# A change to a kernel

A Trainium2 kernel in raw Bass. Each change is traced through the code before it is run; then its result is given, and at the end why.

## The inputs

From the reference program:

~~~python
kernel_name = 'mk_xattn_ffn_d4_seqx_r8_5fcd25'
~~~

The reference program's inputs, by name, type and shape:

~~~text
x: float32 [8, 100, 128]
ctx_1024: float32 [8, 1444, 128]
mask_BxS2_bk0: bool [8, 1444]
mask_BxSxS2_if1: int32 [8, 100, 1444]
L0_xattn_Wq: float32 [128, 128]
L0_xattn_bq: float32 [128]
L0_xattn_Wkv: float32 [256, 128]
L0_xattn_bkv: float32 [256]
L0_xattn_gq: float32 [16, 8]
L0_xattn_gk: float32 [16, 8]
L0_xattn_Wo: float32 [128, 128]
L0_xattn_bo: float32 [128]
L0_ffn_gate_w: float32 [8, 128]
L0_ffn_w13_weight: float32 [8, 512, 128]
L0_ffn_w2_weight: float32 [8, 128, 256]
L1_xattn_Wq: float32 [128, 1024]
L1_xattn_Wk: float32 [128, 1024]
L1_xattn_Wv: float32 [128, 1024]
L1_xattn_Wo: float32 [1024, 128]
L1_ffn_Wq: float32 [128, 2560]
L1_ffn_Wkv: float32 [128, 5120]
L1_ffn_Ws: float32 [128, 40]
L1_ffn_Wd: float32 [128, 40]
L1_ffn_Wo: float32 [64, 640]
L2_xattn_Wq: float32 [128, 128]
L2_xattn_bq: float32 [128]
L2_xattn_Wk: float32 [128, 128]
L2_xattn_bk: float32 [128]
L2_xattn_Wv: float32 [128, 128]
L2_xattn_bv: float32 [128]
L2_xattn_Wo: float32 [128, 128]
L2_xattn_bo: float32 [128]
L2_ffn_gate_w: float32 [16, 128]
L2_ffn_w1: float32 [16, 128, 64]
L2_ffn_w3: float32 [16, 128, 64]
L2_ffn_w2: float32 [16, 64, 128]
L3_xattn_Wq: float32 [128, 128]
L3_xattn_bq: float32 [128]
L3_xattn_Wk: float32 [128, 128]
L3_xattn_bk: float32 [128]
L3_xattn_Wv: float32 [128, 128]
L3_xattn_bv: float32 [128]
L3_xattn_Wo: float32 [128, 128]
L3_xattn_bo: float32 [128]
L3_ffn_w_gate: float32 [128, 8]
L3_ffn_c_fc: float32 [8, 128, 384]
L3_ffn_c_proj: float32 [8, 192, 128]
~~~

## The kernel

This version passes the check below. Parts that the changes do not touch are left out, as marked.

~~~python
from contextlib import ExitStack
import concourse.bass as bass
from concourse import mybir
F32 = mybir.dt.float32
BF16 = mybir.dt.bfloat16
I32 = mybir.dt.int32
U8 = mybir.dt.uint8
ALU = mybir.AluOpType
ACT = mybir.ActivationFunctionType
AX = mybir.AxisListType.X
B = 8
T = 100
D = 128
S = 1444
H = 16
CT = 12
CW = 128
SP_ = CT * CW
NCH = 3
CH = 482
KN = NCH * CH
PAIRS = H // 2
DH = 8
GROUPS = 4
GH = H // GROUPS
GW = GH * T
VW = DH + 1
PARTS = 3
K_SEQ = (0, 1, 2, 0, 1, 0)
STACK = 6 * 16
BIAS_ROW = STACK
ROWS = BIAS_ROW + 3
PAD_ROW = 64
NEG = -float(2 ** 30)
LOWEST = -3.0e38
P_SLOTS = 8
SMALL = (0, 2, 3)
SLOTS = 4 * B
STEPS = GROUPS * CT
LEAD = 4
AHEAD = GH * NCH + LEAD
END = 1 << 30
MOE = {0: (8, 16, 8), 2: (16, 8, 4), 3: (8, 12, 6)}
CAPACITY = 512
SH, SE, SD, SK = 8, 5, 64, 3
SQ = SH * SE * SD
Z_HEADS = 5
def layer(s):
    return s // B
def elem(s):
    return s % B
KEYS_AT = {16: (15, 9, (1, 3, 5)), 17: (15, 40, (1, 7, 9)), 18: (16, 14, (1, 3, 5)), 19: (17, 0, (1, 3, 5))}
def key_lane(t):
    slot, first, _ = KEYS_AT.get(t, (t - 2, 0, None))
    return STEPS * slot + first
def key_steps(t):
    return (1, 2, 4) if t < 2 else KEYS_AT.get(t, (0, 0, (1, 4, 7)))[2]
def key_banks(t):
    return (6, 7, 6) if t < 2 else (6, 6, 6)
def norm_steps(t):
    return (14, 14, 16) if t < 2 else (16, 18, 20)
def side_at(t):
    return STEPS * (t - 1) if t else -2 * STEPS
def value_steps(t):
    return (24, 25, 26, 27) if t in (2 * B, 2 * B + 1) else (13, 16, 18, 20)
def value_banks(t):
    return (6, 7, 6, 7) if t in (2 * B, 2 * B + 1) else (6, 7, 7, 7)
def context_in(t):
    return ("ctxT_in2" if t == 2 * B + 1 else f"ctxT_in{t % 2}"), t
KEYED = [t for t in range(SLOTS) if layer(t) != 1]
def last_values(s):
    return "values", s, GROUPS - 1, CT - 1 if layer(s) == 1 else 2
UPS = {0: ((24, 6), (27, 7), (29, 6), (32, 7), (34, 6), (37, 7), (42, 7), (44, 6)),
       2: ((24, 6), (27, 7), (30, 6), (33, 7)),
       3: ((24, 6), (27, 7), (29, 6), (32, 7), (37, 6), (37, 7))}
DOWNS = {0: ((39, 6), (50, 7)), 2: ((36, 6), (39, 7), (41, 6), (44, 7)), 3: ((43, 6), (43, 7), (46, 6), (46, 7))}
HM = 6
def pieces(l, up, down):
    return sorted([(at + up, "up", i) for i, (at, _) in enumerate(UPS[l])] +
                  [(at + down, "down", k) for k, (at, _) in enumerate(DOWNS[l])])
def down_units(l):
    if l == 0:
        return [(4 * k + 3, [(e, [(2 * e, 0, 128), (2 * e + 1, 0, 128)]) for e in range(4 * k, 4 * k + 4)])
                for k in (0, 1)]
    if l == 2:
        return [(2 * k + 1, [(2 * m + s, [(m, 64 * s, 64)]) for m in range(4 * k, 4 * k + 4)])
                for k in (0, 1) for s in (0, 1)]
    return [(3 * k + 2, [(2 * m + s, [(3 * m + 2 * s, 0, 128), (3 * m + 1, 64 * s, 64)]) for m in (2 * k, 2 * k + 1)])
            for k in (0, 1) for s in (0, 1)]
LIFTED = (0, 1, 2, 3, 7, 17, 18, 19, 20, 21, 31, 40, 41, 42, 43, 44, 45, 46, 47)
def on_vector(s, k):
    return layer(s) == 1 and k not in LIFTED
class Marks:
    def __init__(self, nc, ctx, known):
        self.nc, self.ctx, self.known = nc, ctx, known
        self.sems, self.count, self.mark, self.unit = {}, {}, {}, {}
        self.units = {6: 0, 7: 0}
    def sem(self, name):
        if name not in self.sems:
            self.sems[name] = self.ctx.enter_context(self.nc.semaphore(name))
        return self.sems[name]
    def result(self):
        return dict(self.mark), dict(self.unit)
    def did(self, name, *key, by=1):
        self.count[name] = self.count.get(name, 0) + by
        self.mark[(name,) + key] = self.count[name]
        return self.sem(name), by
    def seen(self, name, *key):
        return self.sem(name), self.known[0][(name,) + key] if self.known else 1
    def so_far(self, name):
        return self.sem(name), self.count[name]
    def take(self, bank, *key):
        n = self.units[bank]
        self.units[bank] = n + 1
        self.unit[key] = (bank, n + 1)
        return n
    def filled(self, *key):
        return self.sem(f"fill{self.unit[key][0]}"), 1
    def full(self, *key):
        bank, n = self.known[1][key] if self.known else (6, 1)
        return self.sem(f"fill{bank}"), n
    def emptied(self, *key):
        bank, n = self.known[1][key] if self.known else (6, 1)
        return self.sem(f"read{bank}"), 1
    def empty(self, *key):
        bank, n = self.known[1][key] if self.known else (6, 1)
        return self.sem(f"read{bank}"), n
    def bank_of(self, *key):
        return self.known[1][key][0] if self.known else 6
def lane(jobs):
    for base, job in jobs:
        for at in job:
            yield base + at
class Weave:
    def __init__(self, *lanes):
        self.lanes = [[-END, g] for g in lanes]
    def run(self, step):
        for one in self.lanes:
            while one[0] <= step:
                one[0] = next(one[1], END)
def build(nc, a, known):
    with ExitStack() as ctx:
        st = Marks(nc, ctx, known)
        did, seen, so_far = st.did, st.seen, st.so_far
        filled, full, emptied, empty = st.filled, st.full, st.emptied, st.empty
        def sb(name, shape, dt=F32):
            return ctx.enter_context(nc.sbuf_tensor(name, shape, dt))
        ident = sb("ident", [128, 128])
        identb = sb("identb", [128, 128], BF16)
# ... lines 150 to 154 left out
        before = sb("before", [128, 128])
# ... lines 156 to 164 left out
        qt_odd = sb("qt_odd", [128, H * T])
# ... lines 166 to 191 left out
        KS = sb("KS", [128, PAIRS, SP_], BF16)
        qreg = sb("qreg", [128, 2, H * T + 128 - T], BF16)
        QS = [qreg[:, i, 0:H * T].rearrange("p (a n) -> p a n", a=PAIRS) for i in (0, 1)]
# ... lines 195 to 199 left out
        V = [vreg[0:CW, i, :].rearrange("p (c n) -> p c n", n=168) for i in (0, 1)]
        ctxN = [vreg[0:CW, i, 0:CT * D].rearrange("p (c n) -> p c n", n=D) for i in (0, 1)]
        P = sb("P", [128, P_SLOTS, GW])
        accP = sb("accP", [128, 2, GW])
        Osb = sb("Osb", [128, GW])
        oT = sb("oT", [128, 8 * T])
# ... lines 206 to 220 left out
        MZ = sb("MZ", [T, PAIRS, 2, 3], BF16)
# ... lines 222 to 250 left out
        absent = [early[0:T, SP_ + i * SP_ // 2:SP_ + (i + 1) * SP_ // 2].bitcast(BF16) for i in (0, 1)]
        masked = early[0:T, 2 * SP_:2 * SP_ + 2 * CH].rearrange("t (s n) -> t s n", s=2)
        mrow_in = qt_odd[0:B, 0:SP_ // 4]
        mrow = qt_odd[0:B, 512:512 + SP_ // 2].bitcast(BF16)
        bank = [ctx.enter_context(nc.psum_tensor(f"bank{i}", [128, 512], F32)) for i in range(8)]
        as_bf16 = [bank[i][:, :].bitcast(BF16) for i in range(8)]
        heads_ps = bank[5][0:T, 0:H * VW]
        wide_ps, sums_ps = bank[5][:, 0:2 * T], bank[5][:, 2 * T:4 * T]
        shift_small = as_bf16[5][STACK:ROWS, 400:400 + GW]
        def unit_ps(*key):
            return bank[st.bank_of(*key)]
        def unit_bf16(*key):
            return as_bf16[st.bank_of(*key)]
        def of_parity(ap, half, e):
            return ap.rearrange("p (j e q) -> p j e q", j=8, e=2)[:, 4 * half:4 * half + 4, e, :]
        scratch_k = [a["scratch_k"], nc.dram_tensor("scratch_odd", (128, PARTS, SP_), BF16, kind="Internal").ap()]
        def context_of(t):
            return wide_w[:, 0:2, :].rearrange("p a n -> p (a n)")[:, 0:SP_] if t == 2 * B + 1 else ctxT[t % 2][:, :]
# ... lines 269 to 271 left out
            def context(t):
                sp.dma_start(context_of(t), a["ctxT"][elem(t)]).then_inc(*did(*context_in(t), by=16))
            def load(n, l, sem):
                sp.dma_start(w[n, l], a[f"{n}{l}"]).then_inc(*did(sem, by=16))
            def keys_out(t):
                sp.wait_ge(*seen("k_parts", t))
                if t >= 2 and layer(t - 2) != 1:
                    for g in range(GROUPS):
                        sp.wait_ge(*seen(f"ks_in{g}", t - 2))
                sp.dma_start(scratch_k[t % 2][:, :, 0:KN], Kp).then_inc(*did("k_out", t, by=16))
# ... lines 282 to 297 left out
            def contexts():
                for t in range(2, SLOTS):
                    if t == 2 * B + 1:
                        continue
                    if layer(t - 2) == 1:
                        yield STEPS * (t - 1) + 1
                        sp.wait_ge(*seen("scores", t - 2, GROUPS - 1, CT - 1))
                    else:
                        yield STEPS * (t - 3) + max(value_steps(t - 2)) + 2
                        sp.wait_ge(*full("v", t - 2, 3))
                    context(t)
            def odd_context():
                yield STEPS * (2 * B - 2) + 20
                sp.wait_ge(*full("qt", 2 * B - 1, 3))
                context(2 * B + 1)
            def out_at(t):
                return key_lane(t) + (40 if layer(t) == 0 else 21)
            def key_stores():
                for t in KEYED:
                    yield out_at(t)
                    keys_out(t)
            def key_loads():
                for t in KEYED:
                    for g in range(GROUPS):
                        yield max(out_at(t) + 1, STEPS * (t - 1) + CT * (g + 1) if t and layer(t - 1) != 1 else -END)
                        keys_in(t, g)
# ... lines 324 to 345 left out
            def keyed_context():
                for t in range(B, 2 * B):
                    yield STEPS * (t - 1) + 5
                    sp.wait_ge(*seen(*last_values(t - 2)))
                    sp.dma_start(ctxN[t % 2], a["ctxN"][elem(t)]).then_inc(*did(f"ctxN_in{t % 2}", t, by=16))
            def switch_weights():
                for p in range(B, 2 * B):
                    yield STEPS * (p + 1) - 4
                    if p > B:
                        sp.wait_ge(*full("sw", p - 1, 3 * SE - 1))
                    sp.dma_start(swqv, a["swq"]).then_inc(*did("swqv_in", "q", p, by=16))
                    yield STEPS * (p + 1) + 23
                    sp.wait_ge(*full("sw", p, SE - 1))
                    sp.dma_start(swqv, a["swv"]).then_inc(*did("swqv_in", "v", p, by=16))
            def masks():
                for t in range(3 * B, SLOTS):
                    yield STEPS * (t - 2) + 12 if t > 3 * B else STEPS * (t - 1) - 12
                    if t == 3 * B:
                        sp.wait_ge(*full("y1", 2 * B - 1))
                    else:
                        sp.wait_ge(*seen("absent", t - 1))
                    sp.dma_start(mask_in, a["mask"][elem(t)]).then_inc(*did("mask_in", t, by=16))
            def results():
                for p in range(3 * B, SLOTS):
                    yield STEPS * (p + 2) - 2
                    sp.wait_ge(*seen("x_out", p))
                    sp.dma_start(a["out"][elem(p)], x[:, elem(p), :]).then_inc(*did("out_stored", by=16))
# ... lines 373 to 399 left out
            def power(name, s, ap, n):
                pool.tensor_tensor(ap, ap, half_power[0:T, 0:n], ALU.pow).then_inc(*did(name, s))
# ... lines 402 to 416 left out
            def context_bf16(t):
                yield 4
                pool.wait_ge(*seen(*context_in(t)))
                if t == B:
                    pool.wait_ge(*seen("k_out", B - 1))
                elif t >= B + 2:
                    pool.wait_ge(*seen("max_scores", t - 2, STEPS - 1))
                for n in range(4):
                    cols = slice(n * SP_ // 4, (n + 1) * SP_ // 4)
                    pool.tensor_copy(ctxTb[t % 2][:, cols], ctxT[t % 2][:, cols]).then_inc(*did("ctxTb", t, n))
                    yield 5 + n
            def ones_back(t):
                yield 6
                pool.wait_ge(*seen(*last_values(t - 2)))
                pool.memset(V[t % 2][:, :, DH:H * VW:VW], 1.0).then_inc(*did("v_ones", t))
                pool.wait_ge(*so_far("v_ones"))
                pool.wait_ge(*seen("max_scores", t - 2, STEPS - 1))
                pool.memset(qreg[STACK:, t % 2, :], 0.0).then_inc(*did("q_ones", t))
                pool.wait_ge(*so_far("q_ones"))
                pool.memset(qreg[STACK:ROWS, t % 2, :], 1.0).then_inc(*did("q_ones", t))
                pool.wait_ge(*so_far("q_ones"))
            def prepare(t):
                yield 2
                pool.wait_ge(*seen("ln_var_S", t))
                power("ln_rstd_S", t, rstd["S"][:, :], 1)
                if layer(t) == 0:
                    yield 10
                    pool.wait_ge(*seen("q_ms", t))
                    power("q_rms", t, qss[:, :], H)
# ... lines 446 to 477 left out
            def add_up(s, g, c):
                pool.wait_ge(*seen("exp", s, g, c))
                dst = accP[0:CW, g % 2, :]
                src = P[0:CW, (g * CT + c) % P_SLOTS, :]
                if c == 0:
                    if (s, g) > (B, 1):
                        pool.wait_ge(*seen("sums", s - (g < 2), (g - 2) % GROUPS))
                    pool.tensor_copy(dst, src).then_inc(*did("p_added", s, g, c))
                else:
                    pool.wait_ge(*seen("p_added", s, g, c - 1))
                    pool.tensor_tensor(dst, dst, src, ALU.add).then_inc(*did("p_added", s, g, c))
# ... lines 489 to 499 left out
        def _(pe):
            pe.wait_ge(*seen("first_in"))
            pe.wait_ge(*seen("setup"))
            def unit(at, *key):
                n = st.take(at, *key)
                if n:
                    pe.wait_ge(st.sem(f"read{at}"), n)
                return bank[at]
# ... lines 508 to 532 left out
            def values_in(t):
                yield min(value_steps(t))
                pe.wait_ge(*seen(f"weights_in{layer(t)}"))
                pe.wait_ge(*seen(*context_in(t)))
                for u in range(4):
                    yield value_steps(t)[u]
                    ps = unit(value_banks(t)[u], "v", t, u)
                    for c in range(3 * u, 3 * u + 3):
                        mm = pe.matmul(ps[0:CW, (c % 3) * 144:(c % 3) * 144 + 144],
                                       context_of(t)[:, c * CW:(c + 1) * CW], w["wv", layer(t)][:, :], start=True, stop=True)
                    mm.then_inc(*filled("v", t, u))
            def norm_T(n, s, at):
                ps = unit(at, "xnT", n, s)
                pe.wait_ge(*seen(f"xn_{n}", s))
                pe.transpose(ps[:, 0:T], xn[n][:, :], ident[0:T, 0:T]).then_inc(*filled("xnT", n, s))
# ... lines 548 to 667 left out
                def transposed(which, at):
                    src = sq if which == 0 else sk
                    ps = unit(at, "sT", p, which)
                    pe.wait_ge(*seen("expert_sum", p, which, SE - 1))
                    for c in range(4):
                        mm = pe.transpose(ps[:, c * T:(c + 1) * T], src[:, c * 128:(c + 1) * 128], ident[0:T, 0:T])
                    mm.then_inc(*filled("sT", p, which))
# ... lines 675 to 726 left out
                pe.wait_ge(*empty("zT", p))
                for c in range(3):
                    n = 128 if c < 2 else 64
                    mm = pe.matmul(ps[0:T, 0:D], szT[0:n, c * T:(c + 1) * T], swo[0:n, c, :],
                                   start=(c == 0), stop=(c == 2))
                mm.then_inc(*filled("y1", p))
            def max_scores(t, n):
                g, k = divmod(n, GH * NCH)
                i, ch = divmod(k, NCH)
                h = GH * g + i
                l = layer(t)
                if n == 0:
                    if t == 0:
                        pe.wait_ge(*seen("pool_setup"))
                        pe.wait_ge(*seen("const_in"))
                    if l == 1:
                        pe.wait_ge(*seen("qtb", t, 1))
                        pe.wait_ge(*seen("ctxTb", t, 3))
                    else:
                        pe.wait_ge(*empty("qs", t, 0))
                        pe.wait_ge(*empty("qs", t, 1))
                        if t in (2 * B, 2 * B + 1):
                            pe.wait_ge(*seen("q_ones", t))
                if k == 0 and l != 1:
                    pe.wait_ge(*seen(f"ks_in{g}", t))
                if (t, n) >= (0, 2):
                    pe.wait_ge(*seen("max_chunk", t - (n < 2), (n - 2) % STEPS))
                dst = bank[2 + n % 2][:, 0:CH]
                own = slice(h * T, h * T + 128)
                cols = slice(ch * CH, (ch + 1) * CH)
                if l == 1:
                    mm = pe.matmul(dst, qreg[:, t % 2, own], ctxTb[t % 2][:, cols], start=True, stop=True)
                else:
                    mm = pe.matmul(dst, qreg[0:BIAS_ROW + 1, t % 2, own], KS[0:BIAS_ROW + 1, h // 2, cols],
                                   start=True, stop=True)
                mm.then_inc(*did("max_scores", t, n))
            def shift_T(t, g):
                if g == 1:
                    if t and layer(t - 1) != 1:
                        pe.wait_ge(*seen("heads_taken", t - 1))
                    elif t:
                        pe.wait_ge(*seen("oT", t - 1, GROUPS - 1))
                elif layer(t if g else t - 1) == 1 and (t, g) != (B, 0):
                    pe.wait_ge(*(seen("oT", t, g - 2) if g else seen("oT", t - 1, GROUPS - 2)))
                pe.wait_ge(*seen("maxima", t, g))
                if layer(t) == 1:
                    dst = unit(7, "first_shift", t) if (t, g) == (B, 0) else bank[5]
                    for n in range(4):
                        mm = pe.matmul(dst[:, n * T:(n + 1) * T],
                                       MZ[:, 2 * g + n // 2, n % 2, 1 + n % 2:2 + n % 2].to_broadcast([T, 128]),
                                       identb[0:T, 0:T], start=True, stop=True, skip_group_check=True)
                    mm.then_inc(*(filled("first_shift", t) if (t, g) == (B, 0) else did("shift_ps", t, g)))
                    return
                for n in range(4):
                    mm = pe.transpose(shift_small[:, n * T:(n + 1) * T], MZ[:, 2 * g + n // 2, n % 2, :], identb[0:T, 0:T])
                mm.then_inc(*did("shift_ps", t, g))
            def scores(s, g, c):
                l = layer(s)
                t = g * CT + c
                if t == 0 and l == 1:
                    pe.wait_ge(*seen(*context_in(s)))
                    pe.wait_ge(*seen("qtb", s, 1))
                if t == 0 and l == 3:
                    pe.wait_ge(*seen("absent", s))
                    pe.wait_ge(*seen("eyes"))
                lifted = l == 1 and not on_vector(s, t)
                if (s, t) == (B, LIFTED[0]):
                    pe.wait_ge(*seen("lift_in"))
                if c == 0 and l != 1 or lifted and (c == 0 or on_vector(s, t - 1)):
                    pe.wait_ge(*seen("shift", s, g))
                if (s, t) >= (0, 2):
                    last, k = s - (t < 2), (t - 2) % STEPS
                    pe.wait_ge(*seen("shifted" if on_vector(last, k) else "exp", last, k // CT, k % CT))
                ps = bank[t % 2]
                cols = slice(c * CW, (c + 1) * CW)
                if l == 1:
                    mm = pe.matmul(ps[0:CW, 0:GW], ctxT[s % 2][:, cols], qt[s % 2][:, g * GW:(g + 1) * GW], start=True, stop=not lifted)
                    if lifted:
                        mm = pe.matmul(ps[0:CW, 0:GW], lift[:, int(c == CT - 1), :], lifts[:, g % 2, :], start=False, stop=True)
                else:
                    if l == 3:
                        pe.matmul(ps[0:CW, 0:GW], absent[s % 2][:, cols], eyes[0:T, :, :], start=True, stop=False)
                    for n in (0, 1):
                        mm = pe.matmul(ps[0:CW, 2 * T * n:2 * T * (n + 1)], KS[:, 2 * g + n, cols],
                                       QS[s % 2][:, 2 * g + n, :], start=(l != 3), stop=(l != 3 or n == 1))
                mm.then_inc(*did("scores", s, g, c))
            def values(s, g, u):
                pe.wait_ge(*seen("exp", s, g, 4 * u + 3))
                if u == 0:
                    if g:
                        pe.wait_ge(*seen("o_copied", s, g - 1))
                    elif s:
                        pe.wait_ge(*seen("o_copied", s - 1, GROUPS - 1))
                    if g == 0:
                        pe.wait_ge(*empty("v", s, 2))
                        pe.wait_ge(*empty("v", s, 3))
                        if s in (2 * B, 2 * B + 1):
                            pe.wait_ge(*seen("v_ones", s))
                for lo, hi, v0 in ((0, 3 * T, 0), (3 * T, GW, 3 * VW)):
                    for r in range(4):
                        c = 4 * u + r
                        v = GH * VW * g + v0
                        mm = pe.matmul(bank[4][32 * r:32 * r + 32, lo:hi], V[s % 2][:, c, v:v + 32],
                                       P[0:CW, (g * CT + c) % P_SLOTS, lo:hi],
                                       start=(u == 0 and lo == 0), stop=(u == 2), skip_group_check=True)
                mm.then_inc(*did("values", s, g, u))
            def heads_out(s, g):
                pe.wait_ge(*seen("o_copied", s, g))
                for i in range(GH):
                    h = GH * g + i
                    mm = pe.matmul(bank[5][0:T, h * VW:(h + 1) * VW], Osb[:, i * T:(i + 1) * T],
                                   picks[:, i, :], start=True, stop=True, skip_group_check=True)
                mm.then_inc(*did("heads", s, g))
            def wide_values(s, g, c):
                pe.wait_ge(*seen("exp", s, g, c))
                if c == 0:
                    if g:
                        pe.wait_ge(*seen("o_copied", s, g - 1))
                    else:
                        pe.wait_ge(*seen("o_copied", s - 1, GROUPS - 1))
                        pe.wait_ge(*seen(f"ctxN_in{s % 2}", s))
                mm = pe.matmul(bank[4][:, 0:GW], ctxN[s % 2][:, c, :], P[0:CW, (g * CT + c) % P_SLOTS, :],
                               start=(c == 0), stop=(c == CT - 1))
                mm.then_inc(*did("values", s, g, c))
            def wide_sums(s, g):
                pe.wait_ge(*seen("p_added", s, g, CT - 1))
                if (s, g) != (2 * B - 1, GROUPS - 1):
                    pe.wait_ge(*(seen("shift", s, g + 1) if g < GROUPS - 1 else seen("shift", s + 1, 0)))
                for i in range(GH):
                    r = 64 * (i % 2)
                    mm = pe.matmul(sums_ps[r:r + 64, (i // 2) * T:(i // 2 + 1) * T], ones[0:CW, 0:64],
                                   accP[0:CW, g % 2, i * T:(i + 1) * T], start=True, stop=True, skip_group_check=True)
                mm.then_inc(*did("sums", s, g))
            def wide_heads(s, g):
                pe.wait_ge(*seen("o_copied", s, g))
                for i in range(GH):
                    h = GH * g + i
                    r = 64 * (i % 2)
                    mm = pe.matmul(wide_ps[r:r + 64, (i // 2) * T:(i // 2 + 1) * T], w["wv", 1][:, h * 64:(h + 1) * 64],
                                   Osb[:, i * T:(i + 1) * T], start=True, stop=True, skip_group_check=True)
                mm.then_inc(*did("heads", s, g))
            ps = unit(6, "expand")
            for ch in range(NCH):
# ... lines 870 to 878 left out
            for j in range(-2 * STEPS, (SLOTS + 2) * STEPS):
                s, k = divmod(j, STEPS)
                g, c = divmod(k, CT)
                if 0 <= s < SLOTS:
                    scores(s, g, c)
                ps_, pg = divmod(s * GROUPS + g - 1, GROUPS)
                ns, ng = divmod(s * GROUPS + g + 1, GROUPS)
                if c == 10 and 0 <= ns < SLOTS:
                    shift_T(ns, ng)
                if 0 <= s < SLOTS and layer(s) != 1 and c in (6, 10):
                    values(s, g, c // 4 - 1)
                if 0 <= ps_ < SLOTS and layer(ps_) != 1:
                    if c == 2:
                        values(ps_, pg, 2)
                    if c == 7:
                        heads_out(ps_, pg)
                if 0 <= s < SLOTS and layer(s) == 1 and c >= 5:
                    for n in {5: (0, 1), 6: (2, 3)}.get(c, (c - 3,)):
                        wide_values(s, g, n)
                if 0 <= ps_ < SLOTS and layer(ps_) == 1:
                    if c < 3:
# ... lines 900 to 908 left out
        def _(act):
            act.preload_act_table_set("natural_log_exp_and_others")
            act.wait_ge(*seen("setup"))
            def keys(t):
# ... lines 913 to 915 left out
                for ch in range(NCH):
# ... lines 917 to 919 left out
                    if ch == 0:
                        if t == 2 * B:
                            act.wait_ge(*seen("scores", t - 2, GROUPS - 1, CT - 1))
                            act.wait_ge(*seen("max_scores", t - 2, STEPS - 1))
                        elif t:
# ... lines 925 to 937 left out
                if l == 0:
# ... lines 939 to 947 left out
                    for ch in range(NCH):
                        cols = slice(ch * CH, (ch + 1) * CH)
                        yield 23 + 2 * ch
                        if ch == 0:
                            act.wait_ge(*seen("k_normed", t, NCH - 1))
                        act.activation(Kp[:, 0, cols], Kf[:, cols], ACT.Copy).then_inc(*did("k_high", t, ch))
                for ch in range(NCH):
                    cols = slice(ch * CH, (ch + 1) * CH)
                    yield (30 if l == 0 else 13) + 2 * ch
                    act.wait_ge(*seen("k_rest", t, ch))
                    act.activation(Kp[:, 1, cols], Kf[:, cols], ACT.Copy).then_inc(*did("k_middle", t, ch))
            def values_in(t):
                for u in range(4):
                    yield value_steps(t)[u] + 1
                    act.wait_ge(*full("v", t, u))
                    if u == 0 and t >= 2:
                        act.wait_ge(*seen(*last_values(t - 2)))
                    act.activation(V[t % 2][:, 3 * u:3 * u + 3, 0:H * VW].rearrange("p a (h d) -> p a h d", d=VW)[:, :, :, 0:DH],
                                   unit_ps("v", t, u)[0:CW, 0:432].rearrange("p (a h d) -> p a h d", a=3, d=VW)[:, :, :, 0:DH],
                                   ACT.Copy).then_inc(*emptied("v", t, u))
            def prepare(t):
                l = layer(t)
                if l != 1:
# ... lines 971 to 975 left out
                    act.wait_ge(*seen("q_middle", t))
                    act.activation(Qz[:, :, 4, :], Qz[:, :, 3, :], ACT.Copy).then_inc(*did("q_copied", t))
                    yield 23
                    act.wait_ge(*full("qs", t, 0))
                    if t >= 2:
                        act.wait_ge(*seen("max_scores", t - 2, STEPS - 1))
                        act.wait_ge(*seen("scores", t - 2, GROUPS - 1, CT - 1))
                    act.activation(QS[t % 2][0:STACK, 0:4, :].rearrange("p a n -> p (a n)"),
                                   unit_bf16("qs", t, 0)[0:STACK, 0:8 * T], ACT.Copy).then_inc(*emptied("qs", t, 0))
                    return
                yield 10
# ... lines 987 to 989 left out
                else:
                    act.wait_ge(*full("qt", t - 1, 3))
                act.activation(qTh[:, 0:400], unit_ps("qh", t, 0)[:, 0:400], ACT.Copy, scale=0.125).then_inc(*emptied("qh", t, 0))
                for half in (0, 1):
                    yield 16 + 4 * half
                    act.wait_ge(*full("qt", t, 2 * half))
                    if t == B:
                        act.wait_ge(*seen("k_parts", t - 1))
                        act.wait_ge(*seen("scores", t - 2, GROUPS - 1, CT - 1))
                        act.wait_ge(*seen("max_scores", t - 2, STEPS - 1))
                    else:
                        act.wait_ge(*seen("max_scores", t - 2, STEPS - 1))
                        act.wait_ge(*seen("scores", t - 2, GROUPS - 1, CT - 1))
                    act.activation(of_parity(qt[t % 2], half, 0), unit_ps("qt", t, 2 * half)[:, 0:400].rearrange("p (j q) -> p j q", j=4),
                                   ACT.Copy).then_inc(*emptied("qt", t, 2 * half))
                    yield 18 + 4 * half
                    act.wait_ge(*empty("qt", t, 2 * half))
                    act.wait_ge(*empty("qt", t, 2 * half + 1))
                    cols = slice(800 * half, 800 * half + 800)
                    act.activation(qtb[t % 2][:, cols], qt[t % 2][:, cols], ACT.Copy).then_inc(*did("qtb", t, half))
            def ffn(p):
                l = layer(p)
                if l == 1:
                    yield from switch(p)
                    return
                yield 12
                act.wait_ge(*full("attnT", p))
                act.activation(attnT[:, :], unit_ps("attnT", p)[:, 0:T], ACT.Copy).then_inc(*emptied("attnT", p))
                yield 28
                act.wait_ge(*seen("top", p))
                act.activation(ex[:, 0:MOE[l][0]], lg[:, 0:MOE[l][0]], ACT.Exp, bias=small[:, 0:1]).then_inc(*did("route_exp", p))
            def experts(p):
                l = layer(p)
                for at, what, i in pieces(l, 1, 1):
                    if what == "up":
                        yield at
                        act.wait_ge(*full("up", p, i))
                        if i >= HM:
                            act.wait_ge(*full("down", p, 0))
                        elif p and layer(p - 1) != 1:
                            act.wait_ge(*full("down", p - 1, len(DOWNS[layer(p - 1)]) - 1))
                        act.activation(hm[:, i % HM, :], unit_ps("up", p, i)[:, 0:2 * T], ACT.Tanh, scale=0.5
                                       ).then_inc(*did("tanh", p, i))
# ... lines 1033 to 1048 left out
            def switch_out(p):
                yield 59
                act.wait_ge(*full("zT", p))
                act.activation(szT[:, 0:2 * T], unit_ps("zT", p)[:, 0:2 * T], ACT.Copy).then_inc(*did("zT_wide", p))
                act.activation(szT[0:64, 2 * T:3 * T], unit_ps("zT", p)[0:64, 2 * T:3 * T], ACT.Copy).then_inc(*did("zT_rest", p))
                act.wait_ge(*seen("zT_wide", p))
                act.wait_ge(*seen("zT_rest", p))
                act.sem_inc(*emptied("zT", p))
            def exps(s, g, c):
# ... lines 1058 to 1064 left out
                if t >= 0:
                    os, k = divmod(t, STEPS)
                    og, oc = divmod(k, CT)
                    if layer(os) == 1:
                        act.wait_ge(*seen("values", os, og, oc))
                        act.wait_ge(*seen("p_added", os, og, oc))
                    else:
                        act.wait_ge(*seen("values", os, og, oc // 4))
                act.activation(P[0:CW, n, :], bank[c % 2][0:CW, 0:GW], ACT.Exp).then_inc(*did("exp", s, g, c))
            def shift(t, g):
                if (t, g) == (B, 0):
                    act.wait_ge(*full("first_shift", t))
                    act.activation(shifts[:, g % 2, :], unit_ps("first_shift", t)[:, 0:GW], ACT.Copy).then_inc(*emptied("first_shift", t))
                    act.activation(lifts[STACK:STACK + 1, g % 2, :], unit_ps("first_shift", t)[STACK:STACK + 1, 0:GW], ACT.Copy
                                   ).then_inc(*did("shift", t, g))
                    act.wait_ge(*empty("first_shift", t))
                    act.sem_inc(*did("shift", t, g))
                    return
                act.wait_ge(*seen("shift_ps", t, g))
                if layer(t) == 1:
                    act.activation(shifts[:, g % 2, :], bank[5][:, 0:GW], ACT.Copy).then_inc(*did("shift", t, g))
                    act.activation(lifts[STACK:STACK + 1, g % 2, :], bank[5][STACK:STACK + 1, 0:GW], ACT.Copy
                                   ).then_inc(*did("shift", t, g))
                    return
                act.activation(QS[t % 2][STACK:ROWS, 2 * g:2 * g + 2, :].rearrange("p a n -> p (a n)"), shift_small, ACT.Copy
                               ).then_inc(*did("shift", t, g))
            def group_out(s, g):
                if layer(s) == 1:
                    act.wait_ge(*seen("values", s, g, CT - 1))
                else:
                    act.wait_ge(*seen("values", s, g, 2))
                if (s, g) != (0, 0):
                    act.wait_ge(*(seen("heads", s, g - 1) if g else seen("heads", s - 1, GROUPS - 1)))
                act.activation(Osb[:, :], bank[4][:, 0:GW], ACT.Copy).then_inc(*did("o_copied", s, g))
            act.wait_ge(*full("expand"))
            act.activation(expand[:, :], unit_ps("expand")[0:96, 0:128], ACT.Copy, scale=0.5).then_inc(*emptied("expand"))
            side = Weave(lane((STEPS * (p + 1), ffn(p)) for p in range(SLOTS)),
                         lane((STEPS * (p + 1), experts(p)) for p in range(SLOTS) if layer(p) != 1),
# ... lines 1103 to 1106 left out
            for j in range(-2 * STEPS, (SLOTS + 2) * STEPS):
                s, k = divmod(j, STEPS)
                g, c = divmod(k, CT)
                if 0 <= s < SLOTS:
                    exps(s, g, c)
                ps_, pg = divmod(s * GROUPS + g - 1, GROUPS)
                if 0 <= ps_ < SLOTS and c == (3 if layer(ps_) == 1 else 4):
                    group_out(ps_, pg)
                ns, ng = divmod(s * GROUPS + g + 1, GROUPS)
                if c == 10 and 0 <= ns < SLOTS:
                    shift(ns, ng)
                side.run(j)
        @block.vector
        def _(dve):
            V_ = nc.vector
            V_.memset(eps6[:, :], 1e-6).then_inc(*did("setup"))
            dve.wait_ge(*seen("first_in"))
            V_.tensor_copy(identb[:, :], ident[:, :]).then_inc(*did("setup"))
            dve.wait_ge(*seen("const_in"))
            V_.tensor_tensor(gqk[:, 0, :], gqk[:, 0, :], gqk[:, 1, :], ALU.mult).then_inc(*did("constants"))
# ... lines 1127 to 1131 left out
            def link(ins, order):
                ins.then_inc(*did(order))
                return so_far(order)
# ... lines 1135 to 1148 left out
            def prepare(t):
                l = layer(t)
                X = x[:, elem(t), :]
# ... lines 1152 to 1239 left out
            def keys(t):
                for ch in range(NCH):
                    cols = slice(ch * CH, (ch + 1) * CH)
                    yield norm_steps(t)[ch] + 1
                    dve.wait_ge(*full("k_rms", t, ch))
                    dve.wait_ge(*seen("k_biased", t, ch))
                    V_.tensor_tensor(Kf[:, cols], Kf[:, cols], unit_ps("k_rms", t, ch)[:, 0:CH], ALU.mult
                                     ).then_inc(*emptied("k_rms", t, ch))
                    dve.wait_ge(*empty("k_rms", t, ch))
                    dve.sem_inc(*did("k_normed", t, ch))
# ... lines 1250 to 1274 left out
            def ffn(p):
                l = layer(p)
                X = x[:, elem(p), :]
                F = "order_F"
# ... lines 1279 to 1286 left out
                        dve.wait_ge(*full("sw", p - 1, 3 * SE - 1))
                    V_.tensor_copy(xnT["F"][:, :], unit_ps("xnT", "F", p)[:, 0:T]).then_inc(*emptied("xnT", "F", p))
                    yield from switch(p)
                    return
                e = MOE[l][0]
                yield 8
                dve.wait_ge(*seen("heads", p, GROUPS - 1))
                o3 = heads_ps.rearrange("t (h d) -> t h d", h=H)
                m = link(V_.reciprocal(rsum[:, :], o3[:, :, DH:VW].rearrange("t h d -> t (h d)")), F)
                dve.wait_ge(*m)
                V_.tensor_tensor(attn[:, :].rearrange("t (h d) -> t h d", h=H), o3[:, :, 0:DH],
                                 rsum[:, :].unsqueeze(2).to_broadcast([T, H, DH]), ALU.mult).then_inc(*did("heads_taken", p))
                yield 8.5
                dve.wait_ge(*seen("heads_taken", p))
                V_.tensor_tensor(attn[:, :].rearrange("t (h d) -> t h d", h=H), attn[:, :].rearrange("t (h d) -> t h d", h=H),
                                 w["bv", l][0:T, :].rearrange("t (h d) -> t h d", h=H)[:, :, 0:DH], ALU.add).then_inc(*did("attn", p))
# ... lines 1303 to 1319 left out
                dve.wait_ge(*empty("logits", p))
                V_.tensor_reduce(small[:, 0:1], lg[:, 0:e], AX, ALU.max, negate=True).then_inc(*did("top", p))
                yield 29
                dve.wait_ge(*seen("route_exp", p))
# ... lines 1324 to 1366 left out
            def experts(p):
                l = layer(p)
                X = x[:, elem(p), :]
# ... lines 1370 to 1398 left out
            def switch(p):
                F = "order_F"
                X = x[:, elem(p), :]
# ... lines 1402 to 1475 left out
            def switch_out(p):
                X = x[:, elem(p), :]
                yield 57
                dve.wait_ge(*seen("z_sums", p))
                dve.wait_ge(*seen("z_part", p, SH - 1))
                V_.tensor_tensor(sz, sz, sz_part, ALU.add).then_inc(*did("switch_z", p))
                yield 61
                dve.wait_ge(*full("y1", p))
                V_.tensor_tensor(X, X, unit_ps("y1", p)[0:T, 0:D], ALU.add).then_inc(*emptied("y1", p))
                dve.wait_ge(*empty("y1", p))
                dve.sem_inc(*did("x_out", p))
            def maxima(t, n):
                g, k = divmod(n, GH * NCH)
                i, ch = divmod(k, NCH)
                l = layer(t)
                dve.wait_ge(*seen("max_scores", t, n))
                src = bank[2 + n % 2][0:T, 0:CH]
                if l == 3:
                    if n == 0:
                        dve.wait_ge(*seen("absent", t))
                    if (t, n) >= (3 * B, 2):
                        dve.wait_ge(*seen("max_chunk", t - (n < 2), (n - 2) % STEPS))
                    V_.tensor_tensor_reduce(masked[:, n % 2, :], src, absent[t % 2][:, ch * CH:(ch + 1) * CH],
                                            1.0, LOWEST, ALU.add, ALU.max, mxp[:, GH * g + i, ch:ch + 1]
                                            ).then_inc(*did("max_chunk", t, n))
                else:
                    V_.reduce_max(mxp[:, GH * g + i, ch:ch + 1], src, AX).then_inc(*did("max_chunk", t, n))
                if k == GH * NCH - 1:
                    dve.wait_ge(*seen("max_chunk", t, n))
                    V_.tensor_reduce(MZ[:, :, :, :].rearrange("t p e k -> t p (e k)")[:, 2 * g:2 * g + 2, 1:6:4],
                                     mxp[:, 4 * g:4 * g + 4, :].rearrange("t (p e) c -> t p e c", e=2), AX, ALU.max, negate=True
                                     ).then_inc(*did("maxima", t, g))
            def subtract(s, g, c):
                dve.wait_ge(*seen("scores", s, g, c))
                if c == 0 or not on_vector(s, g * CT + c - 1):
                    dve.wait_ge(*seen("shift", s, g))
                os, k = divmod(STEPS * s + g * CT + c - P_SLOTS, STEPS)
                og, oc = divmod(k, CT)
                if layer(os) == 1:
                    dve.wait_ge(*seen("values", os, og, oc))
                    dve.wait_ge(*seen("p_added", os, og, oc))
                else:
                    dve.wait_ge(*seen("values", os, og, oc // 4))
                dst = P[0:CW, (g * CT + c) % P_SLOTS, :]
                src = bank[c % 2][0:CW, 0:GW]
# ... lines 1521 to 1523 left out
                else:
                    V_.tensor_tensor(dst, src, shifts[:, g % 2, :], ALU.add).then_inc(*did("shifted", s, g, c))
            def wide_out(s, g):
                dve.wait_ge(*seen("sums", s, g))
                if g == 0 and s > B:
                    dve.wait_ge(*full("y", s - 1))
                m = link(V_.reciprocal(over_sums[:, :], sums_ps), "order_M")
                dve.wait_ge(*seen("heads", s, g))
                dve.wait_ge(*m)
                V_.tensor_tensor(oT[:, 2 * g * T:(2 * g + 2) * T], wide_ps, over_sums[:, :], ALU.mult).then_inc(*did("oT", s, g))
            side = Weave(lane((STEPS * (p + 1), ffn(p)) for p in range(SLOTS)),
                         lane((STEPS * (p + 1), experts(p)) for p in range(SLOTS) if layer(p) != 1),
# ... lines 1536 to 1584 left out
    def values(v):
        v = v.reshape(v.shape[0], H, DH)
        return r(np.concatenate([v, np.zeros((v.shape[0], H, 1), f)], 2).reshape(v.shape[0], H * VW))
    def value_bias(v):
        v = v.reshape(1, H, DH)
        v = np.concatenate([v, np.ones((1, H, 1), f)], 2).reshape(H * VW)
        return wide(v)
# ... lines 1592 to 1605 left out
    def in_rows(v):
        return r(v.reshape(-1, 128, v.shape[1]).transpose(1, 0, 2))
# ... lines 1608 to 1632 left out
def kernel(**inputs):
# ... lines 1634 to 1640 left out
    for _ in range(2):
        nc = bacc.Bacc("TRN2", target_bir_lowering=False, num_devices=1)
        a = {n: nc.dram_tensor(f"in_{n}", v.shape, mybir.dt.from_np(v.dtype), kind="ExternalInput").ap()
             for n, v in arrays.items()}
        a["scratch_k"] = nc.dram_tensor("scratch_k", (128, PARTS, SP_), BF16, kind="Internal").ap()
        a["out"] = nc.dram_tensor("out_x", (B, T, D), F32, kind="ExternalOutput").ap()
# ... lines 1647 to 1650 left out
~~~

## The check

Each version is built for the chip and then run in the instruction-level simulator with its race detector on. The run must end, and the outputs must be finite and agree with the reference within bounds. A version can fail by a data race, a semaphore race, a deadlock, NaN or inf, wrong values, a read of memory that it has not written, or a refusal by the build. The simulator fills memory that was never written with NaN and refuses most reads of bytes that still belong to an earlier tile.

## Change 1, to the kernel above

~~~diff
--- before.py
+++ after.py
@@ -68,6 +68,29 @@
 def context_in(t):
     return ("ctxT_in2" if t == 2 * B + 1 else f"ctxT_in{t % 2}"), t
 KEYED = [t for t in range(SLOTS) if layer(t) != 1]
+def tenants():
+    place, turn, last = {}, 0, {}
+    for t in range(SLOTS):
+        two = layer(t) == 1 or t == 2 * B
+        turn = 0 if two else turn
+        for n in range(STEPS):
+            if n % CT == 2:
+                s, g = (t, n // CT - 1) if n >= CT else (t - 1, GROUPS - 1)
+                if s >= 0 and layer(s) != 1:
+                    b = 5 if two else (2, 3, 5)[turn % 3]
+                    place["shift", s, g] = b, last.get(b)
+                    last[b] = "shift", s, g
+                    turn += 1
+            b = 2 + n % 2 if two else (2, 3, 5)[turn % 3]
+            place["max", t, n] = b, last.get(b)
+            last[b] = "max", t, n
+            turn += 1
+        if t == 2 * B - 1:
+            last[5] = "heads", t, GROUPS - 1
+    b = (2, 3, 5)[turn % 3]
+    place["shift", SLOTS - 1, GROUPS - 1] = b, last[b]
+    return place
+TENANTS = tenants()
 def last_values(s):
     return "values", s, GROUPS - 1, CT - 1 if layer(s) == 1 else 2
 UPS = {0: ((24, 6), (27, 7), (29, 6), (32, 7), (34, 6), (37, 7), (42, 7), (44, 6)),
@@ -254,9 +277,9 @@
         mrow = qt_odd[0:B, 512:512 + SP_ // 2].bitcast(BF16)
         bank = [ctx.enter_context(nc.psum_tensor(f"bank{i}", [128, 512], F32)) for i in range(8)]
         as_bf16 = [bank[i][:, :].bitcast(BF16) for i in range(8)]
-        heads_ps = bank[5][0:T, 0:H * VW]
         wide_ps, sums_ps = bank[5][:, 0:2 * T], bank[5][:, 2 * T:4 * T]
-        shift_small = as_bf16[5][STACK:ROWS, 400:400 + GW]
+        heads_ps = bank[4][0:T, GW:GW + GH * VW]
+        heads_in = qt_odd[0:T, 1280:1280 + H * VW]
         def unit_ps(*key):
             return bank[st.bank_of(*key)]
         def unit_bf16(*key):
@@ -730,6 +753,8 @@
                     mm = pe.matmul(ps[0:T, 0:D], szT[0:n, c * T:(c + 1) * T], swo[0:n, c, :],
                                    start=(c == 0), stop=(c == 2))
                 mm.then_inc(*filled("y1", p))
+            def read(held):
+                return seen({"max": "max_chunk", "shift": "shift", "heads": "oT"}[held[0]], *held[1:])
             def max_scores(t, n):
                 g, k = divmod(n, GH * NCH)
                 i, ch = divmod(k, NCH)
@@ -749,9 +774,10 @@
                             pe.wait_ge(*seen("q_ones", t))
                 if k == 0 and l != 1:
                     pe.wait_ge(*seen(f"ks_in{g}", t))
-                if (t, n) >= (0, 2):
-                    pe.wait_ge(*seen("max_chunk", t - (n < 2), (n - 2) % STEPS))
-                dst = bank[2 + n % 2][:, 0:CH]
+                at, held = TENANTS["max", t, n]
+                if held:
+                    pe.wait_ge(*read(held))
+                dst = bank[at][:, 0:CH]
                 own = slice(h * T, h * T + 128)
                 cols = slice(ch * CH, (ch + 1) * CH)
                 if l == 1:
@@ -761,13 +787,12 @@
                                    start=True, stop=True)
                 mm.then_inc(*did("max_scores", t, n))
             def shift_T(t, g):
-                if g == 1:
-                    if t and layer(t - 1) != 1:
-                        pe.wait_ge(*seen("heads_taken", t - 1))
-                    elif t:
-                        pe.wait_ge(*seen("oT", t - 1, GROUPS - 1))
-                elif layer(t if g else t - 1) == 1 and (t, g) != (B, 0):
-                    pe.wait_ge(*(seen("oT", t, g - 2) if g else seen("oT", t - 1, GROUPS - 2)))
+                if (t, g) == (B, 1):
+                    pe.wait_ge(*seen("shift", B - 1, GROUPS - 1))
+                elif layer(t) == 1 and (t, g) != (B, 0):
+                    pe.wait_ge(*(seen("oT", t, g - 2) if g >= 2 else seen("oT", t - 1, GROUPS - 2 + g)))
+                elif (t, g) == (2 * B, 0):
+                    pe.wait_ge(*seen("oT", t - 1, GROUPS - 2))
                 pe.wait_ge(*seen("maxima", t, g))
                 if layer(t) == 1:
                     dst = unit(7, "first_shift", t) if (t, g) == (B, 0) else bank[5]
@@ -777,8 +802,11 @@
                                        identb[0:T, 0:T], start=True, stop=True, skip_group_check=True)
                     mm.then_inc(*(filled("first_shift", t) if (t, g) == (B, 0) else did("shift_ps", t, g)))
                     return
+                at, held = TENANTS["shift", t, g]
+                if held:
+                    pe.wait_ge(*read(held))
                 for n in range(4):
-                    mm = pe.transpose(shift_small[:, n * T:(n + 1) * T], MZ[:, 2 * g + n // 2, n % 2, :], identb[0:T, 0:T])
+                    mm = pe.transpose(as_bf16[at][STACK:ROWS, n * T:(n + 1) * T], MZ[:, 2 * g + n // 2, n % 2, :], identb[0:T, 0:T])
                 mm.then_inc(*did("shift_ps", t, g))
             def scores(s, g, c):
                 l = layer(s)
@@ -812,6 +840,11 @@
                 mm.then_inc(*did("scores", s, g, c))
             def values(s, g, u):
                 pe.wait_ge(*seen("exp", s, g, 4 * u + 3))
+                if u == 1:
+                    if g:
+                        pe.wait_ge(*seen("heads_in", s, g - 1))
+                    elif s and layer(s - 1) != 1:
+                        pe.wait_ge(*seen("heads_in", s - 1, GROUPS - 1))
                 if u == 0:
                     if g:
                         pe.wait_ge(*seen("o_copied", s, g - 1))
@@ -833,12 +866,13 @@
             def heads_out(s, g):
                 pe.wait_ge(*seen("o_copied", s, g))
                 for i in range(GH):
-                    h = GH * g + i
-                    mm = pe.matmul(bank[5][0:T, h * VW:(h + 1) * VW], Osb[:, i * T:(i + 1) * T],
+                    mm = pe.matmul(heads_ps[:, i * VW:(i + 1) * VW], Osb[:, i * T:(i + 1) * T],
                                    picks[:, i, :], start=True, stop=True, skip_group_check=True)
                 mm.then_inc(*did("heads", s, g))
             def wide_values(s, g, c):
                 pe.wait_ge(*seen("exp", s, g, c))
+                if (s, g, c) == (B, 0, 4):
+                    pe.wait_ge(*seen("heads_in", s - 1, GROUPS - 1))
                 if c == 0:
                     if g:
                         pe.wait_ge(*seen("o_copied", s, g - 1))
@@ -993,6 +1027,8 @@
                 for half in (0, 1):
                     yield 16 + 4 * half
                     act.wait_ge(*full("qt", t, 2 * half))
+                    if t == B + 1:
+                        act.wait_ge(*seen("heads_taken", B - 1))
                     if t == B:
                         act.wait_ge(*seen("k_parts", t - 1))
                         act.wait_ge(*seen("scores", t - 2, GROUPS - 1, CT - 1))
@@ -1086,8 +1122,13 @@
                     act.activation(lifts[STACK:STACK + 1, g % 2, :], bank[5][STACK:STACK + 1, 0:GW], ACT.Copy
                                    ).then_inc(*did("shift", t, g))
                     return
-                act.activation(QS[t % 2][STACK:ROWS, 2 * g:2 * g + 2, :].rearrange("p a n -> p (a n)"), shift_small, ACT.Copy
-                               ).then_inc(*did("shift", t, g))
+                act.activation(QS[t % 2][STACK:ROWS, 2 * g:2 * g + 2, :].rearrange("p a n -> p (a n)"),
+                               as_bf16[TENANTS["shift", t, g][0]][STACK:ROWS, 0:GW], ACT.Copy).then_inc(*did("shift", t, g))
+            def heads_out(s, g):
+                act.wait_ge(*seen("heads", s, g))
+                if g == 0 and s and layer(s - 1) != 1:
+                    act.wait_ge(*seen("heads_taken", s - 1))
+                act.activation(heads_in[:, 36 * g:36 * g + 36], heads_ps, ACT.Copy).then_inc(*did("heads_in", s, g))
             def group_out(s, g):
                 if layer(s) == 1:
                     act.wait_ge(*seen("values", s, g, CT - 1))
@@ -1112,6 +1153,8 @@
                 ps_, pg = divmod(s * GROUPS + g - 1, GROUPS)
                 if 0 <= ps_ < SLOTS and c == (3 if layer(ps_) == 1 else 4):
                     group_out(ps_, pg)
+                if c == 7 and 0 <= ps_ < SLOTS and layer(ps_) != 1:
+                    heads_out(ps_, pg)
                 ns, ng = divmod(s * GROUPS + g + 1, GROUPS)
                 if c == 10 and 0 <= ns < SLOTS:
                     shift(ns, ng)
@@ -1290,8 +1333,8 @@
                     return
                 e = MOE[l][0]
                 yield 8
-                dve.wait_ge(*seen("heads", p, GROUPS - 1))
-                o3 = heads_ps.rearrange("t (h d) -> t h d", h=H)
+                dve.wait_ge(*seen("heads_in", p, GROUPS - 1))
+                o3 = heads_in.rearrange("t (h d) -> t h d", h=H)
                 m = link(V_.reciprocal(rsum[:, :], o3[:, :, DH:VW].rearrange("t h d -> t (h d)")), F)
                 dve.wait_ge(*m)
                 V_.tensor_tensor(attn[:, :].rearrange("t (h d) -> t h d", h=H), o3[:, :, 0:DH],
@@ -1489,7 +1532,7 @@
                 i, ch = divmod(k, NCH)
                 l = layer(t)
                 dve.wait_ge(*seen("max_scores", t, n))
-                src = bank[2 + n % 2][0:T, 0:CH]
+                src = bank[TENANTS["max", t, n][0]][0:T, 0:CH]
                 if l == 3:
                     if n == 0:
                         dve.wait_ge(*seen("absent", t))
~~~

### Trace

**1. The hunks in order.**
- `tenants()`/`TENANTS`: gives each max chunk and each shift a bank among 2, 3, 5 and its previous holder.
- `heads_ps` moves from bank 5 to bank 4, columns 400:436. `heads_in` is qt_odd columns 1280:1424. `shift_small` goes.
- PE `read(held)` is new. `max_scores` waits on the holder and writes `bank[at]`.
- `shift_T`: its fixed waits change, a holder wait is added, and the bank comes from the table.
- `values` u == 1 and `wide_values` (B,0,4) wait on heads_in.
- PE `heads_out` writes four 9-column pieces in bank 4.
- ACT: a heads_taken wait in `prepare` at B+1, the shift read from the table's bank, a new `heads_out` at c == 7.
- DVE: `ffn` reads heads_in, and `maxima` reads the table's bank.

**2. Does the table's order match issue order?** AHEAD = 12 + 4 = 16. `shift_T(t,g)` is issued at j = 48t + 12g - 2, where max index 12g + 14 is due. The table places shift (t,g) at n = 12(g+1) + 2, the same number. The exact `max_scores` call is left out, but the constants agree. First trips: max (0,0) gets bank 2, (0,1) bank 3, (0,2) bank 5, each with no holder; (0,3) gets bank 2, held by max (0,0), so it waits on max_chunk (0,0). `maxima` reads the same table entry. Early rotation closes.

**3. Bank 5 entering layer 1 (t = 8).** `two` is true, so max goes to 2 + n % 2, and shift (7,3) goes to bank 5 at n = 2. `shift_T(8,0)` uses a bank 7 unit. `shift_T(8,1)` waits on `seen("shift", B - 1, GROUPS - 1)`, the ACT read of bank 5. Closed by that line. Later layer 1 shifts wait on oT two groups back; for (9,0) that is oT(8,2), whose group finished earlier.

**4. Bank 5 leaving layer 1 (t = 16).** At the end of the t = 15 trip the table runs `last[5] = "heads", t, GROUPS - 1`, giving ("heads",15,3). In the t = 16 trip `two` is true, since t == 2 * B.
- n = 0, 1: max in banks 2, 3.
- n = 2: (s,g) = (15,3) has layer 1 and is skipped.
- n = 3 to 13: banks 2 and 3 only, so last[5] is untouched.
- n = 14: (s,g) = (16,0), b = 5, held = ("heads",15,3).

So `TENANTS["shift", 16, 0]` is (5, ("heads",15,3)). `read` maps "heads" to "oT", making the wait `seen("oT", 15, 3)`. Every oT increment comes from `wide_out`, one for each of 8 × 4 groups, so the value is 32, reached only by the very last one.

**5. Can oT(15,3) arrive before that wait?** `shift_T(16,0)` is called where `c == 10 and 0 <= ns < SLOTS` with ns = 16, ng = 0, which is s = 15, g = 3, c = 10. Layer(16) is 2, so the early return for layer 1 is not taken. The branch `elif (t, g) == (2 * B, 0)` waits on oT(15,2), then the holder wait asks for oT(15,3) too.

What produces oT(15,3):
- `wide_out(15,3)` on DVE: `dve.wait_ge(*seen("sums", s, g))` and `seen("heads", s, g)`.
- sums(15,3) comes from PE `wide_sums`, which waits on p_added(15,3,11), which in `add_up` waits on exp(15,3,11).
- That exponential is of bank[11 % 2] as filled by scores(15,3,11).
- scores(15,3,11) is issued by PE at c = 11, one step after the blocked `shift_T`.
- heads(15,3) needs o_copied(15,3), whose `group_out` waits on values(15,3,11). At c = 10 PE has reached at most n = 7 of `wide_values`; the rest follows on the same queue.

PE stands at an instruction whose semaphore depends on PE instructions behind it. The TensorE queue may pull weight loads ahead, but the Trainium skill's TensorE page says matmuls keep program order, so scores(15,3,11) cannot overtake. Parts of `exps` are left out; no unseen line there can supply a PE matmul not yet issued. This cycle holds on every schedule.

**6. Did the removed code have this cycle?** Its g == 0 case waited on oT(t-1, 2), and oT(t-1, 3) only at g == 1, twelve steps later, when the group had drained. The new table puts the later dependency on g == 0. The cycle is new.

**7. Heads in bank 4 and the written bits.** `values(s,g,0)` runs at c = 6 with `start=(u == 0 and lo == 0)`; `heads_out` for the previous group runs at c = 7 with `start=True`, output 100 partitions, hence four quadrants. By the Trainium skill's PSUM page such a start clears the bits of the whole 2 KiB bank over those quadrants. At c = 10, `values(s,g,1)` has start False and finds bits clear in columns 0:400, so it overwrites the u = 0 sums. Group (0,1) already loses chunks 0 to 3. Finite but wrong attention follows, a second fault, visible only when outputs are compared. The same clear hits `wide_values` at (8,0) between n = 3 and n = 4.

**8. Bank 4 conflicts.** PE heads waits on o_copied, so ACT's read of 0:400 has ended. ACT reads 400:436 after heads, and PE's next write there (u = 1, or wide n = 4 at c = 7) waits on heads_in. In the (8,0) case `heads_out` precedes `wide_values` in the same step. No collision there.

**9. heads_in storage and operands.** mrow covers qt_odd columns 512:1280 and heads_in begins at 1280, disjoint. All 144 columns are written by four 36-column copies before `ffn` waits on heads_in (p,3). ACT reads PSUM fp32 and writes SBUF, which is legal. The first ACT overwrite at B + 1 waits on heads_taken(B-1). DVE's own odd-parity copies into qt_odd are in left-out lines, so nothing is claimed of them.

**10. Weighing.** Two faults stand: the clear of open sums in bank 4, and the wait of `shift_T(16,0)` on oT(15,3). The first only changes numbers, and outputs are compared after the run ends. The second stops PE at slot 15, group 3, step 10, so the run should never end. The forecast is a deadlock, with wrong values hidden behind it.

Verdict before the run: it deadlocks (chance of passing: 2 in 100).

### Result

The version deadlocked.

~~~text
DeadlockException: Deadlock detected!
simulate(): machine quiescent with 45 timeline(s) still parked — deadlock:
  core 0 I-11926: parked on SemWait { wait: SyncWait { sync_type: semaphore, id: 176, ant_name: Some("oT"), wait_mode: sem_ge_imm, wait_value: Some(32), wait_reg: None }, receive_overhead_ns: 29 }
  core 0 I-24395: parked on SemWait { wait: SyncWait { sync_type: semaphore, id: 166, ant_name: Some("shift_ps"), wait_mode: sem_ge_imm, wait_value: Some(64), wait_reg: None }, receive_overhead_ns: 8 }
  core 0 I-2916: parked on SemWait { wait: SyncWait { sync_type: semaphore, id: 145, ant_name: Some("exp"), wait_mode: sem_ge_imm, wait_value: Some(768), wait_reg: None }, receive_overhead_ns: 8 }
[cut]
~~~

## Trying a fix

Step 5: `oT` 32 is oT(15,3), `shift_ps` 64 the blocked shift_T(16,0), `exp` 768 exp(15,3,11). The "heads" holder belongs to shift (16,1). Step 7's clear is mended too: heads pieces must not start, except (31,3), which no later `values` start precedes.

~~~diff
--- before.py
+++ after.py
@@ -80,5 +80,5 @@
                     b = 5 if two else (2, 3, 5)[turn % 3]
                     place["shift", s, g] = b, last.get(b)
-                    last[b] = "shift", s, g
+                    last[b] = ("heads", s - 1, GROUPS - 1) if (s, g) == (2 * B, 0) else ("shift", s, g)
                     turn += 1
             b = 2 + n % 2 if two else (2, 3, 5)[turn % 3]
@@ -86,6 +86,4 @@
             last[b] = "max", t, n
             turn += 1
-        if t == 2 * B - 1:
-            last[5] = "heads", t, GROUPS - 1
     b = (2, 3, 5)[turn % 3]
     place["shift", SLOTS - 1, GROUPS - 1] = b, last[b]
@@ -868,5 +866,5 @@
                 for i in range(GH):
                     mm = pe.matmul(heads_ps[:, i * VW:(i + 1) * VW], Osb[:, i * T:(i + 1) * T],
-                                   picks[:, i, :], start=True, stop=True, skip_group_check=True)
+                                    picks[:, i, :], start=((s, g) == (SLOTS - 1, GROUPS - 1)), stop=True, skip_group_check=True)
                 mm.then_inc(*did("heads", s, g))
             def wide_values(s, g, c):
~~~

Shift (16,0) keeps its oT(15,2) wait; (16,1) waits on oT(15,3), and scores(16,0,0) already waited on shift (16,0). `values` u == 0, or wide n == 0 at (8,0), clears columns 400:436 before heads writes them, so each piece overwrites and the open sums keep their bits. The risks are how the simulator treats a piece without start inside an open group, and left-out users of bank 5 or `qt_odd`. A pass is likely. Chance of passing: 80 in 100.

The patched version passed the check.

The run confirms that both edits together end with right numbers in the simulator; the patched version was not run on a chip. It cures the cycle: the wait on oT(15,3) moves to shift (16,1), where the kernel before the change had it, and bank rotation and heads in bank 4 stay. The `start` edit was not tested alone, so step 7's fault is not proven by a run.

## Why change 1 failed

The deciding rule comes from the code: a wait may not need work issued behind it on its own queue. Before the change, shift (16,0) asked only for oT(15,2), and oT(15,3) was asked for at g == 1, after the group's last matmuls had been issued. The TensorE page of the Trainium skill says that matmuls start and complete in program order, so a chip would hang too (not run).

The trace in hindsight. The forecast was right, and steps 4 and 5 decided it. Step 5's "at most n = 7" is loose: `shift_T` precedes `wide_values` in each trip, so n = 6 was the last issued. Step 1 says that the table places each shift, which is too wide: `tenants` skips the shifts of layer 1, as step 4 has it. Step 5 left part of `exps` unseen, and step 2 the `max_scores` call, without harm. Step 7's second fault rests on the rule for the written bits cited there and was hidden by the deadlock; no run had it alone. The patched version avoids it by letting the heads pieces rely on bits that the starting matmuls of the open group (in `values`, one for each quadrant) have cleared, with a start kept for (31,3). Step 9's doubt about odd-parity copies into `qt_odd` is met only by the simulator pass.

To carry over. When fixed waits on a PSUM bank are replaced by a table of previous holders, check for each wait, above all at a phase switch, that the holder's release does not need work that the same engine issues after the wait.
